# A change to a kernel

A Trainium2 kernel in raw Bass. Each change is traced through the code before it is run; then its result is given, and at the end why.

## The inputs

From the reference program:

~~~python
kernel_name = 'mk_decoder_postln_d1_seqx_r8_3fd1f5'
~~~

The reference program's inputs, by name, type and shape:

~~~text
x: float32 [16, 128, 128]
ctx_1024: float32 [16, 128, 128]
L0_attn_w_qkv: float32 [384, 128]
L0_attn_w_out: float32 [128, 128]
L0_attn_b_out: float32 [128]
L0_xattn_Wq: float32 [128, 8]
L0_xattn_bq: float32 [8]
L0_xattn_Wout: float32 [128, 128]
L0_xattn_bout: float32 [128]
L0_ffn_Wg: float32 [128, 8]
L0_ffn_bg: float32 [8]
L0_ffn_W1: float32 [8, 128, 256]
L0_ffn_b1: float32 [8, 256]
L0_ffn_W2: float32 [8, 256, 128]
L0_ffn_b2: float32 [8, 128]
L0_ffn_gamma: float32 [128]
L0_ffn_beta: float32 [128]
~~~

## The kernel

This version passes the check below. Parts that the changes do not touch are left out, as marked.

~~~python
from contextlib import ExitStack
import concourse.bass as bass
import numpy as np
from concourse import mybir
ALU = mybir.AluOpType
ACT = mybir.ActivationFunctionType
AX_X = mybir.AxisListType.X
F32 = mybir.dt.float32
BF16 = mybir.dt.bfloat16
F32R = mybir.dt.float32r
U32 = mybir.dt.uint32
P = 128
B = 16
S = P
D = P
H, HD = 16, 8
SCALE = HD ** -0.5
QUAD = 4
WIDE = 32
SLOT = 64
PIECES = 6
MROW = PIECES * HD
K_AT = H * SLOT + 2 * HD
STACK = K_AT + H * SLOT
XC = 8
NF = S // 2 + 1
TOPK = int(2 * np.log(256))
E, FF = 8, 256
CH = FF // P
NCH = E * CH
G = 4
GT = B // G
EPS = 1e-5
SELECTED = -1.0e30
QKV = 3 * D + 2 * XC
DEEP = 4
LOADS = ((0, 1), (1, 4), (4, 8), (8, 16))
def constant_tables():
# ... lines 39 to 44 left out
    tables = {
        "rope_cos": np.tile(np.concatenate([cos, cos], 1), (1, 2 * H)),
        "rope_sin": np.tile(np.concatenate([-sin, sin], 1), (1, 2 * H)),
# ... lines 48 to 52 left out
        "expert_no": np.tile(np.arange(E), (P, GT)),
# ... lines 54 to 68 left out
def wait(eng, sem, value):
    if isinstance(value, int) and value <= 0:
        return
    eng.wait_ge(sem, value)
def build_program(nc, a, out):
    with ExitStack() as ctx:
        def sb(name, shape, dt=F32):
            return ctx.enter_context(nc.sbuf_tensor(name, shape, dt))
        def sem(name):
            return ctx.enter_context(nc.semaphore(name))
        score_pair = ctx.enter_context(nc.psum_tensor("score_pair", [P, 1024], F32))
        scoreT_pair = ctx.enter_context(nc.psum_tensor("scoreT_pair", [P, 1024], F32))
        bank = [score_pair[:, 0:512], score_pair[:, 512:1024], scoreT_pair[:, 0:512], scoreT_pair[:, 512:1024]]
        bank += [ctx.enter_context(nc.psum_tensor(f"bank{i}", [P, 512], F32)) for i in range(4, 8)]
        qkv_bank, turn_bank, pv_bank, out_bank = bank[4:8]
# ... lines 84 to 87 left out
        def tab(name, p=P):
            return table[0:p, cols[name][0]:cols[name][1]]
# ... lines 90 to 96 left out
        B_OUT, B_XOUT, GAMMA, BETA = range(4)
# ... lines 98 to 111 left out
        prob = [early[:, i * B * S:(i + 1) * B * S].rearrange("p (i j s) -> p i j s", i=QUAD, j=QUAD) for i in range(2, 4)]
        x_ext = sb("x_ext", [P, B, D + 2 * XC])
        rot = sb("rot", [P, 2, 2 * D])
        qk = sb("qk", [P, 2 * D])
        rest = sb("rest", [P, 2 * D])
        stack = [sb(f"stack{i}", [P, STACK], BF16) for i in range(2)]
        kT = [sb(f"kT{i}", [P, H // 2, S], BF16) for i in range(DEEP)]
        qT = [sb(f"qT{i}", [P, H // 2, S], BF16) for i in range(DEEP)]
# ... lines 120 to 122 left out
        qkv_all = sb("qkv_all", [P, B, QKV])
        v_pad = [sb(f"v_pad{i}", [P, QUAD, QUAD, WIDE]) for i in range(2)]
        rden = sb("rden", [P, S])
        attnT = sb("attnT", [P, S])
        y1 = [sb(f"y1{i}", [P, D + XC]) for i in range(2)]
        st1 = sb("st1", [P, 6])
        mv1 = [sb(f"mv1{i}", [P, 2]) for i in range(2)]
        ve1 = sb("ve1", [P, 1])
        rs1 = [sb(f"rs1{i}", [P, 1]) for i in range(2)]
        x1_all = sb("x1_all", [P, B, D + XC])
        q_all = sb("q_all", [P, B, XC])
        kf = sb("kf", [NF, 2, 2, P])
# ... lines 135 to 189 left out
        res = bass.AP(qkv_all, 0, [[B * QKV, P], [GT * D, G], [D, GT], [1, D]])
        names = """attn_w cross_w rope_tables first_ident late_tables proj_w x_nat late_w b2_blocks ident_cast apart cleared v_cleared b2_clear
            mean_ready col_mean flat_w turned turned_kept folded fold_w fold_b
            qkv qkv_kept rope_prod qk_rot hi rest_ready mid lo k_tr k_T q_tr q_T score maxed max_rows m_tr m_T
            scoreT prob_ready pv v_padded rden_ready attn_T proj xb_ready xe_ready y1_sum y1_stats y1_aggr ve1_ready rs1_ready
            x1_ready x1_biased q_nat
            k_freq kf_ready q_freq spec_sum spec_part lag_ready corr_ready corr_copied topk
# ... lines 197 to 201 left out
            res_ready""".split()
        s = {n: sem(n) for n in names}
        s_x = [sem(f"x_in{i}") for i in range(len(LOADS))]
        s_m = [sem(f"m_in{i}") for i in range(DEEP)]
        def live(n):
            return 0 <= n < B
        def landed(n):
            return n // DEEP + 1
        n_proj_w, n_late, n_stack_clear = 3, 8, 4
        n_rope = cols["rope_sin"][1]
        n_first = cols["ident"][1]
        def apart(dve):
            dve.sem_inc(s["apart"], 1)
        LOGITS_AT, GAP_AT, GATE_AT, MIX_AT, FIRST_CROSS_AT, CROSS_AT, NEXT_MIX_AT = 3, 5, 8, 9, 10, 11, 1
        ALL = slice(0, GT)
        LAST = (slice(0, GT // 2), slice(GT // 2, GT))
# ... lines 218 to 223 left out
        def _(sp):
            sp.dma_start(wqkv[:, 0:3 * D], a["wqkvT"]).then_inc(s["attn_w"], 16)
            load(sp, 0)
            load(sp, 1)
            sp.dma_start(wo[:, 0:D], a["woT"]).then_inc(s["proj_w"], 16)
            for dst, src in ((bias[:, B_OUT, :], a["b_out"]), (bias[:, B_XOUT, :], a["bout"])):
                sp.dma_start(dst, src.partition_broadcast(P)).then_inc(s["proj_w"], 16)
            load(sp, 2)
            late = ((xwo[:, :], a["xwo"]), (gate_w[:, :], a["gate_w"]), (b1[:, :], a["b1"]),
                    (bias[:, GAMMA, :], a["gamma"].partition_broadcast(P)),
                    (bias[:, BETA, :], a["beta"].partition_broadcast(P)),
                    (gate_b[:, :], a["bg"].partition_broadcast(P)))
            def late_weight(i):
                sp.dma_start(*late[i]).then_inc(s["late_w"], 16)
            def b2_block(n):
                sp.wait_ge(s["b2_clear"], 1)
                sp.dma_start(b2d[n * E:(n + 1) * E, n, :], a["b2"]).then_inc(s["b2_blocks"], 16)
            def spread_maxima(n):
                sp.wait_ge(s["m_T"], n + 1)
                for at in (MROW, SLOT + MROW):
                    rows = slice(at, at + H)
                    sp.dma_start(qT[n % DEEP][rows, :, :], mT[rows, :].unsqueeze(1).broadcast_to([H, H // 2, S]))\
                        .then_inc(s_m[n % DEEP], 16)
            for k in range(B + 5):
                if live(k - 4):
                    spread_maxima(k - 4)
                if k - 4 in range(len(late)):
                    late_weight(k - 4)
                if k - 10 in range(GT):
                    b2_block(k - 10)
            def store(g, tiles):
                sp.wait_ge(s["res_ready"], GT * g + tiles.stop)
                sp.dma_start(out[g * GT + tiles.start:g * GT + tiles.stop].rearrange("n s d -> s n d"), res[:, g, tiles, :])\
                    .then_inc(s["stored"], 16)
            for g in range(G - 1):
                store(g, ALL)
            for tiles in LAST:
                store(G - 1, tiles)
            sp.wait_ge(s["stored"], 16 * (G - 1 + len(LAST)))
        def piece(n, q_row, k_row):
            return bass.AP(stack[n % 2], q_row, [[STACK, P], [K_AT + k_row - q_row, 2], [SLOT, H], [1, HD]])
        def heads(ap):
            return ap.rearrange("p (a h d) -> p a h d", a=2, d=HD)
        maxima_slot = qkv_bank[:, QKV:QKV + S // 2].bitcast(BF16)
        turned_slots = turn_bank[:, :].bitcast(BF16).rearrange("p (c s) -> p c s", c=H // 2)
        def maxima_columns(row):
            return bass.AP(mstack, MROW + row, [[P, P], [2, 2], [SLOT, 2], [QUAD, QUAD]])
        @block.gpsimd
        def _(pool):
            for i in range(2):
                pool.memset(bass.AP(stack[i], MROW, [[STACK, P], [SLOT, H], [1, SLOT - MROW]]), 0.0).then_inc(s["cleared"], 1)
                pool.memset(bass.AP(stack[i], K_AT + MROW, [[STACK, P], [SLOT, H], [1, SLOT - MROW]]), 0.0).then_inc(s["cleared"], 1)
            pool.wait_ge(s["cleared"], n_stack_clear)
            for i in range(2):
                own = bass.AP(stack[i], K_AT + MROW, [[STACK, P], [2 * SLOT + 2, H // 2], [SLOT, 2], [1, 2]])
                pool.memset(own, -1.0).then_inc(s["cleared"], 1)
            for i in range(2):
                pool.memset(v_pad[i][:, :, :, :], 0.0).then_inc(s["v_cleared"], 1)
            pool.memset(b2d[:, :, :], 0.0).then_inc(s["b2_clear"], 1)
            def rope_products(n):
                pool.wait_ge(s["qkv_kept"], n + 1)
                wait(pool, s["qk_rot"], n)
                pool.tensor_tensor(rot[:, 0, :], qkv_all[:, n, 0:2 * D], tab("rope_cos"), ALU.mult)\
                    .then_inc(s["rope_prod"], 1)
                pairs = qkv_all[:, n, 0:2 * D].rearrange("p (h a d) -> p h a d", a=2, d=HD // 2)
                turned = rot[:, 1, :].rearrange("p (h a d) -> p h a d", a=2, d=HD // 2)
                sines = tab("rope_sin").rearrange("p (h a d) -> p h a d", a=2, d=HD // 2)
                for a in range(2):
                    pool.tensor_tensor(turned[:, :, a, :], pairs[:, :, 1 - a, :], sines[:, :, a, :], ALU.mult)\
                        .then_inc(s["rope_prod"], 1)
            def rope_sum(n):
                pool.wait_ge(s["rope_prod"], 3 * n + 3)
                wait(pool, s["hi"], n)
                wait(pool, s["rest_ready"], n)
                pool.tensor_tensor(qk[:, :], rot[:, 0, :], rot[:, 1, :], ALU.add).then_inc(s["qk_rot"], 1)
            def remainder(n):
                pool.wait_ge(s["hi"], n + 1)
                wait(pool, s["lo"], n)
                wait(pool, s["mid"], 2 * n)
                pool.tensor_tensor(heads(rest[:, :]), heads(qk[:, :]), piece(n, 2 * HD, 0), ALU.subtract)\
                    .then_inc(s["rest_ready"], 1)
            def third_piece(n):
                pool.wait_ge(s["rest_ready"], n + 1)
                pool.wait_ge(s["mid"], 2 * n + 1)
                pool.tensor_tensor(piece(n, HD, 4 * HD), heads(rest[:, :]), piece(n, 0, 3 * HD),
                                   ALU.subtract).then_inc(s["lo"], 1)
            def inverse_deviation(n):
                pool.wait_ge(s["y1_aggr"], n + 1)
                wait(pool, s["rs1_ready"], n)
                pool.tensor_tensor(ve1[:, :], mv1[n % 2][:, 1:2], tab("eps")[:, 0:1], ALU.add).then_inc(s["ve1_ready"], 1)
                pool.wait_ge(s["ve1_ready"], n + 1)
                wait(pool, s["x1_ready"], n - 1)
                pool.tensor_tensor(rs1[n % 2][:, :], ve1[:, :], tab("minus_half")[:, 0:1], ALU.pow)\
                    .then_inc(s["rs1_ready"], 1)
            def pad_v(n):
                wait(pool, s["pv"], n - 1)
                dst = bass.AP(v_pad[n % 2], 0,
                              [[QUAD * QUAD * WIDE, P], [QUAD * WIDE, QUAD], [WIDE + HD, QUAD], [1, HD]])
                pool.tensor_copy(dst, qkv_all[:, n, 2 * D:3 * D].rearrange("p (j i d) -> p j i d", j=QUAD, i=QUAD))\
                    .then_inc(s["v_padded"], 1)
            def small_columns(n):
                if n == 0:
                    pool.wait_ge(s["fold_b"], 1)
                    pool.wait_ge(s["cross_w"], 32)
                pool.tensor_tensor(x_ext[:, n, D:D + 2 * XC], qkv_all[:, n, 3 * D:QKV], small_b[:, :], ALU.add)\
                    .then_inc(s["xe_ready"], 1)
            def residual(g):
                if g == 0:
                    pool.wait_ge(s["x_nat"], 16)
                    pool.wait_ge(s["proj_w"], 16 * n_proj_w)
                    pool.wait_ge(s["late_tables"], 16)
                rows = x_ext[:, g * GT:(g + 1) * GT, 0:D]
                pool.tensor_tensor(rows, rows, bias[:, B_OUT, :].unsqueeze(1).broadcast_to([P, GT, D]), ALU.add)\
                    .then_inc(s["xb_ready"], 1)
            def cross_residual(g):
                pool.wait_ge(s["x1_ready"], GT * (g + 1))
                pool.tensor_tensor(x1b[:, g, :, :], x1b[:, g, :, :],
                                   bias[:, B_XOUT, :].unsqueeze(1).broadcast_to([P, GT, D]), ALU.add)\
                    .then_inc(s["x1_biased"], 1)
            pool.wait_ge(s["rope_tables"], 16)
            for k in range(B + 8):
                if live(k - 7):
                    inverse_deviation(k - 7)
                if live(k - 1):
                    remainder(k - 1)
                if live(k - 4):
                    if k == 4:
                        pool.wait_ge(s["v_cleared"], 2)
                    pad_v(k - 4)
                if live(k):
                    rope_products(k)
                    rope_sum(k)
                if live(k - 1):
                    third_piece(k - 1)
                if live(k - 2):
                    small_columns(k - 2)
                if k % GT == 0 and k // GT - 1 in range(G):
                    residual(k // GT - 1)
                if k >= 12 and k % GT == 0:
                    cross_residual(k // GT - 3)
            cross_residual(G - 1)
            pool.wait_ge(s["late_w"], 16 * n_late)
            def expand_v(g):
                wait(pool, s["x_out"], g)
                src = vk_all.rearrange("p (g n) c -> p g n c", g=G)[:, g, :, :].unsqueeze(2).broadcast_to([P, GT, H, XC])
                pool.tensor_copy(vx[:, :, :, :], src).then_inc(s["vx_ready"], 1)
# ... lines 370 to 372 left out
                pool.tensor_tensor(ve[:, tiles], mv[:, tiles, 1], tab("eps")[:, 0:w], ALU.add).then_inc(s[ve_ready], 1)
                pool.wait_ge(s[ve_ready], call + 1)
                pool.tensor_tensor(rs[:, tiles], ve[:, tiles], tab("minus_half")[:, 0:w], ALU.pow)\
# ... lines 376 to 382 left out
            def rsqrt3(call, seen, tiles=ALL):
                rsqrt(call, seen, tiles, "y3_aggr", mv3, ve3, "ve3_ready", rs3, "rs3_ready")
            def rsqrt4(call, seen, tiles=ALL):
                rsqrt(call, seen, tiles, "z_aggr", mv4, ve4, "ve4_ready", rs4, "rs4_ready")
# ... lines 387 to 421 left out
        def _(act):
# ... lines 423 to 426 left out
            def background_load(k):
                if k == 0:
                    act.dma_start(x_ext[:, :, 0:D], a["x"].rearrange("b s d -> s b d")).then_inc(s["x_nat"], 16)
                elif k == 1:
                    act.dma_start(table[:, n_first:], a["tables"][:, n_first:]).then_inc(s["late_tables"], 16)
                elif k == 2:
                    load(act, 3)
                elif k == 3:
                    act.dma_start(w1[:, :].rearrange("d (e f) -> d e f", e=E), a["w1"].rearrange("e d f -> d e f"))\
                        .then_inc(s["late_w"], 16)
                elif k == 5:
                    act.dma_start(w2[:, :, :], a["w2"].rearrange("e (c p) d -> p (e c) d", p=P)).then_inc(s["late_w"], 16)
            def keep_qkv(n):
                act.wait_ge(s["qkv"], n + 1)
                act.activation(qkv_all[:, n, :], qkv_bank[:, 0:QKV], ACT.Copy).then_inc(s["qkv_kept"], 1)
            def first_piece(n):
                act.wait_ge(s["qk_rot"], n + 1)
                if n == 0:
                    act.wait_ge(s["cleared"], n_stack_clear + 2)
                wait(act, s["q_tr"], n - 1)
                dst = bass.AP(stack[n % 2], 2 * HD, [[STACK, P], [SLOT, 2 * H], [HD, 3], [1, HD]])
                src = qk[:, :].rearrange("p (h d) -> p h d", d=HD).unsqueeze(2).broadcast_to([P, 2 * H, 3, HD])
                act.activation(dst, src, ACT.Copy).then_inc(s["hi"], 1)
            def second_piece(n):
                act.wait_ge(s["rest_ready"], n + 1)
                act.activation(piece(n, 0, 3 * HD), heads(rest[:, :]), ACT.Copy).then_inc(s["mid"], 1)
                act.activation(piece(n, 5 * HD, 5 * HD), heads(rest[:, :]), ACT.Copy).then_inc(s["mid"], 1)
            def kT_copy(n):
                act.wait_ge(s["k_tr"], n + 1)
                wait(act, s["scoreT"], 2 * (n - DEEP + 1))
                act.activation(kT[n % DEEP][:, :, :], turned_slots, ACT.Copy).then_inc(s["k_T"], 1)
            def softmax_exp(n, u):
                act.wait_ge(s["scoreT"], 2 * n + u + 1)
                wait(act, s["pv"], n - 1)
                act.activation(prob[n % 2][:, 2 * u:2 * u + 2, :, :],
                               scoreT_pair[:, :].rearrange("p (i j s) -> p i j s", i=2, j=QUAD), ACT.Exp, scale=SCALE)\
                    .then_inc(s["prob_ready"], 1)
            def mT_copy(n):
                act.wait_ge(s["m_tr"], n + 1)
                if n >= 1:
                    act.wait_ge(s_m[(n - 1) % DEEP], 32 * landed(n - 1))
                act.activation(mT[:, :], maxima_slot, ACT.Copy).then_inc(s["m_T"], 1)
            def key_spectrum():
                act.wait_ge(s["k_freq"], 1)
                spectrum = qkv_bank[0:NF, 0:2 * P].rearrange("p (a n) -> p a n", a=2)
                act.activation(kf[:, 0, :, :], spectrum, ACT.Copy).then_inc(s["kf_ready"], 1)
                act.activation(kf[:, 1, 0, :], spectrum[:, 1, :], ACT.Copy).then_inc(s["kf_ready"], 1)
                act.activation(kf[:, 1, 1, :], spectrum[:, 0, :], ACT.Copy, scale=-1.0).then_inc(s["kf_ready"], 1)
            for k in range(B + 5):
                if live(k - 1):
                    first_piece(k - 1)
                if live(k - 2):
                    kT_copy(k - 2)
                if live(k):
                    keep_qkv(k)
                background_load(k)
                if live(k - 5):
                    softmax_exp(k - 5, 0)
                if live(k - 4):
                    mT_copy(k - 4)
                if live(k - 5):
                    softmax_exp(k - 5, 1)
                if live(k - 1):
                    second_piece(k - 1)
            key_spectrum()
            act.wait_ge(s["late_w"], 16 * n_late)
            act.activation(w1_part[:, 0, :], w1[:, :], ACT.Copy).then_inc(s["w1_high"], 1)
            act.wait_ge(s["topk"], 2)
            act.activation(expc[:, :], corr[:, :], ACT.Exp, bias=nmax[:, :]).then_inc(s["expc_ready"], 1)
# ... lines 496 to 503 left out
            def exp_gap(g):
                act.wait_ge(s["gap_ready"], g + 1)
                act.activation(egap[:, :], gap[:, :], ACT.Exp).then_inc(s["egap_ready"], 1)
            def gateT_copy(g):
                act.wait_ge(s["gate_tr"], g + 1)
                act.activation(gateT[:, :], out_bank[0:GT * E, 0:P], ACT.Copy).then_inc(s["gateT_ready"], 1)
# ... lines 510 to 532 left out
        def _(pe):
            def qkv(n):
                for i, (first, end) in enumerate(LOADS):
                    if n == first:
                        pe.wait_ge(s_x[i], 32)
                wait(pe, s["qkv_kept"], n)
                wait(pe, s["m_T"], n - 4)
                if n == 0:
                    pe.matmul(qkv_bank[:, 0:3 * D], xT[:, n, :], wqkv[:, 0:3 * D], start=True, stop=True)
                    pe.wait_ge(s["flat_w"], 1)
                    pe.matmul(qkv_bank[:, 3 * D:3 * D + XC], xT[:, n, :], wqkv[:, 3 * D:3 * D + XC], start=True, stop=True)
                else:
                    pe.matmul(qkv_bank[:, 0:3 * D + XC], xT[:, n, :], wqkv[:, :], start=True, stop=True)
                pe.matmul(qkv_bank[:, 3 * D + XC:QKV], cT[:, n, :], xwq[:, :], start=True, stop=True).then_inc(s["qkv"], 1)
            def scores(n, u):
                if u == 0:
                    pe.wait_ge(s["k_T"], n + 1)
                    pe.wait_ge(s["q_T"], n + 1)
                wait(pe, s["maxed"], 2 * n + u)
                for j in range(QUAD):
                    for side in range(2):
                        at = SLOT * side
                        rows = slice(at, at + MROW)
                        mm = pe.matmul(score_pair[:, (QUAD * side + j) * S:(QUAD * side + j + 1) * S], qT[n % DEEP][rows, 2 * j + u, :],
                                       kT[n % DEEP][rows, 2 * j + u, :], start=True, stop=True, tile_position=(at, 0))
                mm.then_inc(s["score"], 1)
            def scoresT(n, u):
                if u == 0:
                    pe.wait_ge(s_m[n % DEEP], 32 * landed(n))
                wait(pe, s["prob_ready"], 2 * n + u)
                for j in range(QUAD):
                    for side in range(2):
                        at = SLOT * side
                        rows = slice(at, at + SLOT)
                        mm = pe.matmul(scoreT_pair[:, (QUAD * side + j) * S:(QUAD * side + j + 1) * S], kT[n % DEEP][rows, 2 * j + u, :],
                                       qT[n % DEEP][rows, 2 * j + u, :], start=True, stop=True, tile_position=(at, 0))
                mm.then_inc(s["scoreT"], 1)
            def transposes(n, at, done):
                for c in range(H // 2):
                    mm = pe.transpose(turned_slots[:, c, :], stack[n % 2][:, at + 2 * c * SLOT:at + 2 * (c + 1) * SLOT], ident16[:, :])
                mm.then_inc(done, 1)
            def k_transposes(n):
                if n == 0:
                    pe.wait_ge(s["ident_cast"], 1)
                pe.wait_ge(s["lo"], n + 1)
                pe.wait_ge(s["mid"], 2 * (n + 1))
                wait(pe, s["q_T"], n)
                transposes(n, K_AT, s["k_tr"])
            def q_transposes(n):
                pe.wait_ge(s["k_T"], n + 1)
                transposes(n, 0, s["q_tr"])
            def maxima_transpose(n):
                pe.wait_ge(s["max_rows"], 2 * (n + 1))
                pe.wait_ge(s["qkv_kept"], min(n + 5, B))
                pe.transpose(maxima_slot, mstack[:, :], ident16[:, :]).then_inc(s["m_tr"], 1)
            def weighted(n):
                if n == 0:
                    pe.wait_ge(s["late_tables"], 16)
                dst = pv_bank
                for i in range(QUAD):
                    if i % 2 == 0:
                        pe.wait_ge(s["prob_ready"], 2 * n + i // 2 + 1)
                    if i == 0:
                        pe.wait_ge(s["v_padded"], n + 1)
                        wait(pe, s["attn_T"], n)
                    for j in range(QUAD):
                        pe.matmul(dst[WIDE * j:WIDE * (j + 1), 0:S], v_pad[n % 2][:, j, i, :], prob[n % 2][:, i, j, :],
                                  start=(i == 0), stop=(i == QUAD - 1), tile_position=(0, WIDE * j),
                                  skip_group_check=True)
                    for j in range(QUAD):
                        mm = pe.matmul(dst[WIDE * j:WIDE * (j + 1), S:2 * S], tab("head_ones")[:, i * WIDE:(i + 1) * WIDE], prob[n % 2][:, i, j, :],
                                       start=False, stop=(i == QUAD - 1), tile_position=(0, WIDE * j),
                                       skip_group_check=True)
                mm.then_inc(s["pv"], 1)
            def project(n):
                if n == 0:
                    pe.wait_ge(s["fold_w"], 1)
                pe.wait_ge(s["attn_T"], n + 1)
                wait(pe, s["y1_sum"], n)
                pe.matmul(out_bank[:, 0:D + XC], attnT[:, :], wo[:, :], start=True, stop=True).then_inc(s["proj"], 1)
            def fold_cross_query():
                pe.wait_ge(s["proj_w"], 16 * n_proj_w)
                pe.wait_ge(s["first_ident"], 16)
                pe.transpose(out_bank[:, D:2 * D], wo[:, 0:D], ident)
                pe.transpose(out_bank[:, 2 * D:3 * D], bias[:, B_OUT, :], ident).then_inc(s["turned"], 1)
                pe.wait_ge(s["turned_kept"], 1)
                pe.matmul(out_bank[:, 3 * D:3 * D + XC], turned_w[:, 0, :], wqkv[:, 3 * D:3 * D + XC], start=True, stop=True)
                pe.matmul(out_bank[:, 3 * D + XC:QKV], turned_w[:, 1, :], wqkv[:, 3 * D:3 * D + XC], start=True, stop=True)\
                    .then_inc(s["folded"], 1)
            dft = tab("dft")
            def spectrum(dst, src, done):
                pe.matmul(dst[0:NF, 0:P], dft[:, 0:NF], src, start=True, stop=True)
                pe.matmul(dst[0:NF, P:2 * P], dft[:, NF:2 * NF], src, start=True, stop=True).then_inc(s[done], 1)
            def key_spectrum():
                pe.wait_ge(s["xe_ready"], B)
                pe.wait_ge(s["m_T"], B)
                spectrum(qkv_bank, vk_all, "k_freq")
            pe.wait_ge(s["mean_ready"], 1)
            pe.wait_ge(s["cross_w"], 32)
            pe.matmul(out_bank[:, 0:XC], mean_w[:, :], xwq[:, :], start=True, stop=True).then_inc(s["col_mean"], 1)
            pe.wait_ge(s["attn_w"], 16)
            for k in range(B + 6):
                if live(k - 4):
                    scores(k - 4, 1)
                if live(k - 2):
                    k_transposes(k - 2)
                if live(k):
                    qkv(k)
                if k == 1:
                    fold_cross_query()
                if live(k - 5):
                    scoresT(k - 5, 0)
                if live(k - 3):
                    scores(k - 3, 0)
                if live(k - 4):
                    maxima_transpose(k - 4)
                if live(k - 2):
                    q_transposes(k - 2)
                if live(k - 5):
                    scoresT(k - 5, 1)
                if live(k - 6):
                    project(k - 6)
                if live(k - 5):
                    weighted(k - 5)
                if k == B + 4:
                    key_spectrum()
            pe.wait_ge(s["q_nat"], 1)
# ... lines 660 to 689 left out
            def gate_transpose(g):
                pe.wait_ge(s["gate_ready"], g + 1)
                pe.transpose(out_bank[0:GT * E, 0:P], gate_now[:, :], ident).then_inc(s["gate_tr"], 1)
# ... lines 693 to 761 left out
        def _(dve):
            def maxima(n, u):
                dve.wait_ge(s["score"], 2 * n + u + 1)
                if u == 0:
                    wait(dve, s["max_rows"], 2 * n)
                dve.tensor_reduce(rowmax[:, H // 2 * u:H // 2 * (u + 1)],
                                  score_pair[:, :].rearrange("p (r t) -> p r t", t=S), AX_X, ALU.max).then_inc(s["maxed"], 1)
            def pieces_of_maxima(n):
                dve.wait_ge(s["maxed"], 2 * (n + 1))
                wait(dve, s["m_tr"], n)
                rows = rowmax[:, :].rearrange("p (u a j) -> p u a j", u=2, a=2)
                dve.tensor_copy(maxima_columns(0), rows).then_inc(s["max_rows"], 1)
                dve.wait_ge(s["max_rows"], 2 * n + 1)
                dve.tensor_tensor(maxima_columns(1), rows, maxima_columns(0), ALU.subtract).then_inc(s["max_rows"], 1)
            def qT_copy(n):
                dve.wait_ge(s["q_tr"], n + 1)
                wait(dve, s["scoreT"], 2 * (n - DEEP + 1))
                dve.tensor_copy(qT[n % DEEP][:, :, :], turned_slots).then_inc(s["q_T"], 1)
            def divide(n):
                dve.wait_ge(s["pv"], n + 1)
                dve.reciprocal(rden[:, :], pv_bank[:, S:2 * S]).then_inc(s["rden_ready"], 1)
                dve.wait_ge(s["rden_ready"], n + 1)
                wait(dve, s["proj"], n)
                dve.tensor_tensor(attnT[:, :], pv_bank[:, 0:S], rden[:, :], ALU.mult).then_inc(s["attn_T"], 1)
            def residual_statistics(n):
                dve.wait_ge(s["proj"], n + 1)
                dve.wait_ge(s["xb_ready"], n // GT + 1)
                dve.wait_ge(s["xe_ready"], n + 1)
                dve.tensor_tensor(y1[n % 2][:, :], out_bank[:, 0:D + XC], x_ext[:, n, 0:D + XC], ALU.add).then_inc(s["y1_sum"], 1)
                dve.wait_ge(s["y1_sum"], n + 1)
                dve.bn_stats(st1[:, :], y1[n % 2][:, 0:D]).then_inc(s["y1_stats"], 1)
                dve.wait_ge(s["y1_stats"], n + 1)
                apart(dve)
                dve.bn_aggr(mv1[n % 2][:, :], st1[:, :]).then_inc(s["y1_aggr"], 1)
            def normal_rows(n):
                dve.wait_ge(s["rs1_ready"], n + 1)
                dve.tensor_scalar(x1_all[:, n, :], y1[n % 2][:, :], mv1[n % 2][:, 0:1], rs1[n % 2][:, :],
                                  ALU.subtract, ALU.mult).then_inc(s["x1_ready"], 1)
            def cross_queries():
                dve.wait_ge(s["x1_ready"], B)
                dve.tensor_tensor(q_all[:, :, :], x1_all[:, :, D:D + XC], xbq.unsqueeze(1).broadcast_to([P, B, XC]), ALU.add)\
                    .then_inc(s["q_nat"], 1)
            def fold_cross_query():
                dve.wait_ge(s["turned"], 1)
                dve.tensor_copy(turned_w[:, :, :], out_bank[:, D:3 * D].rearrange("p (a e) -> p a e", a=2)).then_inc(s["turned_kept"], 1)
                dve.wait_ge(s["folded"], 1)
                dve.tensor_copy(wo[:, D:D + XC], out_bank[:, 3 * D:3 * D + XC]).then_inc(s["fold_w"], 1)
                dve.tensor_copy(small_b[:, 0:XC], out_bank[:, 3 * D + XC:QKV]).then_inc(s["fold_b"], 1)
# ... lines 810 to 813 left out
                .then_inc(s["flat_w"], 1)
            dve.wait_ge(s["first_ident"], 16)
            dve.tensor_copy(ident16[:, :], ident).then_inc(s["ident_cast"], 1)
            fold_cross_query()
            for k in range(B + 8):
                if live(k - 4):
                    maxima(k - 4, 1)
                    pieces_of_maxima(k - 4)
                if live(k - 7):
                    normal_rows(k - 7)
                if live(k - 6):
                    divide(k - 6)
                if live(k - 2):
                    qT_copy(k - 2)
                if live(k - 3):
                    maxima(k - 3, 0)
                if live(k - 6):
                    residual_statistics(k - 6)
            cross_queries()
            dve.wait_ge(s["late_w"], 16 * n_late)
            dve.wait_ge(s["q_freq"], 1)
# ... lines 835 to 896 left out
            ROUTE = 17
# ... lines 898 to 1033 left out
def kernel(x, ctx_1024, L0_attn_w_qkv, L0_attn_w_out, L0_attn_b_out, L0_xattn_Wq, L0_xattn_bq, L0_xattn_Wout,
# ... lines 1035 to 1048 left out
    a = {name: nc.dram_tensor(f"in_{name}", v.shape, mybir.dt.from_np(v.dtype), kind="ExternalInput").ap()
         for name, v in arrays.items()}
    out = nc.dram_tensor("out", (B, S, D), F32, kind="ExternalOutput").ap()
# ... lines 1052 to 1055 left out
~~~

## The check

Each version is built for the chip and then run in the instruction-level simulator with its race detector on. The run must end, and the outputs must be finite and agree with the reference within bounds. A version can fail by a data race, a semaphore race, a deadlock, NaN or inf, wrong values, a read of memory that it has not written, or a refusal by the build. The simulator fills memory that was never written with NaN and refuses most reads of bytes that still belong to an earlier tile.

## Change 1, to the kernel above

~~~diff
--- before.py
+++ after.py
@@ -124,11 +124,11 @@
         v_pad = [sb(f"v_pad{i}", [P, QUAD, QUAD, WIDE]) for i in range(2)]
         rden = sb("rden", [P, S])
         attnT = sb("attnT", [P, S])
-        y1 = [sb(f"y1{i}", [P, D + XC]) for i in range(2)]
+        y1 = [sb(f"y1{i}", [P, D + XC]) for i in range(DEEP)]
         st1 = sb("st1", [P, 6])
-        mv1 = [sb(f"mv1{i}", [P, 2]) for i in range(2)]
+        mv1 = [sb(f"mv1{i}", [P, 2]) for i in range(DEEP)]
         ve1 = sb("ve1", [P, 1])
-        rs1 = [sb(f"rs1{i}", [P, 1]) for i in range(2)]
+        rs1 = [sb(f"rs1{i}", [P, 1]) for i in range(DEEP)]
         x1_all = sb("x1_all", [P, B, D + XC])
         q_all = sb("q_all", [P, B, XC])
         kf = sb("kf", [NF, 2, 2, P])
@@ -190,7 +190,7 @@
         res = bass.AP(qkv_all, 0, [[B * QKV, P], [GT * D, G], [D, GT], [1, D]])
         names = """attn_w cross_w rope_tables first_ident late_tables proj_w x_nat late_w b2_blocks ident_cast apart cleared v_cleared b2_clear
             mean_ready col_mean flat_w turned turned_kept folded fold_w fold_b
-            qkv qkv_kept rope_prod qk_rot hi rest_ready mid lo k_tr k_T q_tr q_T score maxed max_rows m_tr m_T
+            qkv qkv_kept rope_prod qk_rot hi rest_ready mid mid_copy lo k_tr k_T score maxed max_rows m_tr m_T
             scoreT prob_ready pv v_padded rden_ready attn_T proj xb_ready xe_ready y1_sum y1_stats y1_aggr ve1_ready rs1_ready
             x1_ready x1_biased q_nat
             k_freq kf_ready q_freq spec_sum spec_part lag_ready corr_ready corr_copied topk
@@ -202,6 +202,7 @@
             res_ready""".split()
         s = {n: sem(n) for n in names}
         s_x = [sem(f"x_in{i}") for i in range(len(LOADS))]
+        s_qT = [sem(f"qT_in{i}") for i in range(DEEP)]
         s_m = [sem(f"m_in{i}") for i in range(DEEP)]
         def live(n):
             return 0 <= n < B
@@ -238,6 +239,11 @@
             def b2_block(n):
                 sp.wait_ge(s["b2_clear"], 1)
                 sp.dma_start(b2d[n * E:(n + 1) * E, n, :], a["b2"]).then_inc(s["b2_blocks"], 16)
+            def q_transpose(n):
+                wait(sp, s["scoreT"], 2 * (n - DEEP + 1))
+                sp.wait_ge(s["mid_copy"], n + 1)
+                sp.wait_ge(s["lo"], n + 1)
+                sp.dma_start_transpose(out=qT[n % DEEP][:, :, :], in_=stack[n % 2][:, 0:H * SLOT]).then_inc(s_qT[n % DEEP], 16)
             def spread_maxima(n):
                 sp.wait_ge(s["m_T"], n + 1)
                 for at in (MROW, SLOT + MROW):
@@ -245,6 +251,8 @@
                     sp.dma_start(qT[n % DEEP][rows, :, :], mT[rows, :].unsqueeze(1).broadcast_to([H, H // 2, S]))\
                         .then_inc(s_m[n % DEEP], 16)
             for k in range(B + 5):
+                if live(k - 2):
+                    q_transpose(k - 2)
                 if live(k - 4):
                     spread_maxima(k - 4)
                 if k - 4 in range(len(late)):
@@ -268,6 +276,33 @@
         turned_slots = turn_bank[:, :].bitcast(BF16).rearrange("p (c s) -> p c s", c=H // 2)
         def maxima_columns(row):
             return bass.AP(mstack, MROW + row, [[P, P], [2, 2], [SLOT, 2], [QUAD, QUAD]])
+        def rope_products(eng, n):
+            eng.wait_ge(s["qkv_kept"], n + 1)
+            wait(eng, s["qk_rot"], n)
+            eng.tensor_tensor(rot[:, 0, :], qkv_all[:, n, 0:2 * D], tab("rope_cos"), ALU.mult)\
+                .then_inc(s["rope_prod"], 1)
+            pairs = qkv_all[:, n, 0:2 * D].rearrange("p (h a d) -> p h a d", a=2, d=HD // 2)
+            turned = rot[:, 1, :].rearrange("p (h a d) -> p h a d", a=2, d=HD // 2)
+            sines = tab("rope_sin").rearrange("p (h a d) -> p h a d", a=2, d=HD // 2)
+            for a in range(2):
+                eng.tensor_tensor(turned[:, :, a, :], pairs[:, :, 1 - a, :], sines[:, :, a, :], ALU.mult)\
+                    .then_inc(s["rope_prod"], 1)
+        def rope_sum(eng, n):
+            eng.wait_ge(s["rope_prod"], 3 * n + 3)
+            wait(eng, s["hi"], n)
+            wait(eng, s["rest_ready"], n)
+            eng.tensor_tensor(qk[:, :], rot[:, 0, :], rot[:, 1, :], ALU.add).then_inc(s["qk_rot"], 1)
+        def remainder(eng, n):
+            eng.wait_ge(s["hi"], n + 1)
+            wait(eng, s["lo"], n)
+            wait(eng, s["mid_copy"], n)
+            eng.tensor_tensor(heads(rest[:, :]), heads(qk[:, :]), piece(n, 2 * HD, 0), ALU.subtract)\
+                .then_inc(s["rest_ready"], 1)
+        def third_piece(eng, n):
+            eng.wait_ge(s["rest_ready"], n + 1)
+            eng.wait_ge(s["mid"], n + 1)
+            eng.tensor_tensor(piece(n, HD, 4 * HD), heads(rest[:, :]), piece(n, 0, 3 * HD),
+                               ALU.subtract).then_inc(s["lo"], 1)
         @block.gpsimd
         def _(pool):
             for i in range(2):
@@ -280,40 +315,13 @@
             for i in range(2):
                 pool.memset(v_pad[i][:, :, :, :], 0.0).then_inc(s["v_cleared"], 1)
             pool.memset(b2d[:, :, :], 0.0).then_inc(s["b2_clear"], 1)
-            def rope_products(n):
-                pool.wait_ge(s["qkv_kept"], n + 1)
-                wait(pool, s["qk_rot"], n)
-                pool.tensor_tensor(rot[:, 0, :], qkv_all[:, n, 0:2 * D], tab("rope_cos"), ALU.mult)\
-                    .then_inc(s["rope_prod"], 1)
-                pairs = qkv_all[:, n, 0:2 * D].rearrange("p (h a d) -> p h a d", a=2, d=HD // 2)
-                turned = rot[:, 1, :].rearrange("p (h a d) -> p h a d", a=2, d=HD // 2)
-                sines = tab("rope_sin").rearrange("p (h a d) -> p h a d", a=2, d=HD // 2)
-                for a in range(2):
-                    pool.tensor_tensor(turned[:, :, a, :], pairs[:, :, 1 - a, :], sines[:, :, a, :], ALU.mult)\
-                        .then_inc(s["rope_prod"], 1)
-            def rope_sum(n):
-                pool.wait_ge(s["rope_prod"], 3 * n + 3)
-                wait(pool, s["hi"], n)
-                wait(pool, s["rest_ready"], n)
-                pool.tensor_tensor(qk[:, :], rot[:, 0, :], rot[:, 1, :], ALU.add).then_inc(s["qk_rot"], 1)
-            def remainder(n):
-                pool.wait_ge(s["hi"], n + 1)
-                wait(pool, s["lo"], n)
-                wait(pool, s["mid"], 2 * n)
-                pool.tensor_tensor(heads(rest[:, :]), heads(qk[:, :]), piece(n, 2 * HD, 0), ALU.subtract)\
-                    .then_inc(s["rest_ready"], 1)
-            def third_piece(n):
-                pool.wait_ge(s["rest_ready"], n + 1)
-                pool.wait_ge(s["mid"], 2 * n + 1)
-                pool.tensor_tensor(piece(n, HD, 4 * HD), heads(rest[:, :]), piece(n, 0, 3 * HD),
-                                   ALU.subtract).then_inc(s["lo"], 1)
             def inverse_deviation(n):
                 pool.wait_ge(s["y1_aggr"], n + 1)
                 wait(pool, s["rs1_ready"], n)
-                pool.tensor_tensor(ve1[:, :], mv1[n % 2][:, 1:2], tab("eps")[:, 0:1], ALU.add).then_inc(s["ve1_ready"], 1)
+                pool.tensor_tensor(ve1[:, :], mv1[n % DEEP][:, 1:2], tab("eps")[:, 0:1], ALU.add).then_inc(s["ve1_ready"], 1)
                 pool.wait_ge(s["ve1_ready"], n + 1)
-                wait(pool, s["x1_ready"], n - 1)
-                pool.tensor_tensor(rs1[n % 2][:, :], ve1[:, :], tab("minus_half")[:, 0:1], ALU.pow)\
+                wait(pool, s["x1_ready"], n - DEEP + 1)
+                pool.tensor_tensor(rs1[n % DEEP][:, :], ve1[:, :], tab("minus_half")[:, 0:1], ALU.pow)\
                     .then_inc(s["rs1_ready"], 1)
             def pad_v(n):
                 wait(pool, s["pv"], n - 1)
@@ -341,27 +349,27 @@
                                    bias[:, B_XOUT, :].unsqueeze(1).broadcast_to([P, GT, D]), ALU.add)\
                     .then_inc(s["x1_biased"], 1)
             pool.wait_ge(s["rope_tables"], 16)
-            for k in range(B + 8):
-                if live(k - 7):
-                    inverse_deviation(k - 7)
-                if live(k - 1):
-                    remainder(k - 1)
+            for k in range(B + 9):
+                if live(k - 1) and k > 1:
+                    rope_sum(pool, k - 1)
+                if live(k) and k > 0:
+                    rope_products(pool, k)
+                if live(k - 1) and k > 1:
+                    remainder(pool, k - 1)
+                if live(k - 4):
+                    small_columns(k - 4)
+                if live(k - 8):
+                    inverse_deviation(k - 8)
                 if live(k - 4):
                     if k == 4:
                         pool.wait_ge(s["v_cleared"], 2)
                     pad_v(k - 4)
-                if live(k):
-                    rope_products(k)
-                    rope_sum(k)
-                if live(k - 1):
-                    third_piece(k - 1)
-                if live(k - 2):
-                    small_columns(k - 2)
-                if k % GT == 0 and k // GT - 1 in range(G):
+                if live(k - 1) and k > 1:
+                    third_piece(pool, k - 1)
+                if k % GT == 1 and k // GT - 1 in range(G):
                     residual(k // GT - 1)
-                if k >= 12 and k % GT == 0:
-                    cross_residual(k // GT - 3)
-            cross_residual(G - 1)
+            for g in range(G):
+                cross_residual(g)
             pool.wait_ge(s["late_w"], 16 * n_late)
             def expand_v(g):
                 wait(pool, s["x_out"], g)
@@ -443,14 +451,17 @@
                 act.wait_ge(s["qk_rot"], n + 1)
                 if n == 0:
                     act.wait_ge(s["cleared"], n_stack_clear + 2)
-                wait(act, s["q_tr"], n - 1)
+                wait(act, s["k_tr"], n - 1)
+                if n >= 2:
+                    act.wait_ge(s_qT[(n - 2) % DEEP], 16 * landed(n - 2))
                 dst = bass.AP(stack[n % 2], 2 * HD, [[STACK, P], [SLOT, 2 * H], [HD, 3], [1, HD]])
                 src = qk[:, :].rearrange("p (h d) -> p h d", d=HD).unsqueeze(2).broadcast_to([P, 2 * H, 3, HD])
                 act.activation(dst, src, ACT.Copy).then_inc(s["hi"], 1)
             def second_piece(n):
                 act.wait_ge(s["rest_ready"], n + 1)
                 act.activation(piece(n, 0, 3 * HD), heads(rest[:, :]), ACT.Copy).then_inc(s["mid"], 1)
-                act.activation(piece(n, 5 * HD, 5 * HD), heads(rest[:, :]), ACT.Copy).then_inc(s["mid"], 1)
+            def second_copy(n):
+                act.activation(piece(n, 5 * HD, 5 * HD), heads(rest[:, :]), ACT.Copy).then_inc(s["mid_copy"], 1)
             def kT_copy(n):
                 act.wait_ge(s["k_tr"], n + 1)
                 wait(act, s["scoreT"], 2 * (n - DEEP + 1))
@@ -473,19 +484,21 @@
                 act.activation(kf[:, 1, 0, :], spectrum[:, 1, :], ACT.Copy).then_inc(s["kf_ready"], 1)
                 act.activation(kf[:, 1, 1, :], spectrum[:, 0, :], ACT.Copy, scale=-1.0).then_inc(s["kf_ready"], 1)
             for k in range(B + 5):
+                if live(k - 5):
+                    softmax_exp(k - 5, 0)
+                if live(k - 2):
+                    second_copy(k - 2)
+                if live(k - 4):
+                    mT_copy(k - 4)
+                if live(k):
+                    keep_qkv(k)
+                background_load(k)
+                if live(k - 5):
+                    softmax_exp(k - 5, 1)
                 if live(k - 1):
                     first_piece(k - 1)
                 if live(k - 2):
                     kT_copy(k - 2)
-                if live(k):
-                    keep_qkv(k)
-                background_load(k)
-                if live(k - 5):
-                    softmax_exp(k - 5, 0)
-                if live(k - 4):
-                    mT_copy(k - 4)
-                if live(k - 5):
-                    softmax_exp(k - 5, 1)
                 if live(k - 1):
                     second_piece(k - 1)
             key_spectrum()
@@ -547,7 +560,7 @@
             def scores(n, u):
                 if u == 0:
                     pe.wait_ge(s["k_T"], n + 1)
-                    pe.wait_ge(s["q_T"], n + 1)
+                    pe.wait_ge(s_qT[n % DEEP], 16 * landed(n))
                 wait(pe, s["maxed"], 2 * n + u)
                 for j in range(QUAD):
                     for side in range(2):
@@ -575,35 +588,31 @@
                 if n == 0:
                     pe.wait_ge(s["ident_cast"], 1)
                 pe.wait_ge(s["lo"], n + 1)
-                pe.wait_ge(s["mid"], 2 * (n + 1))
-                wait(pe, s["q_T"], n)
+                pe.wait_ge(s["mid_copy"], n + 1)
+                wait(pe, s["k_T"], n)
                 transposes(n, K_AT, s["k_tr"])
-            def q_transposes(n):
-                pe.wait_ge(s["k_T"], n + 1)
-                transposes(n, 0, s["q_tr"])
             def maxima_transpose(n):
                 pe.wait_ge(s["max_rows"], 2 * (n + 1))
                 pe.wait_ge(s["qkv_kept"], min(n + 5, B))
                 pe.transpose(maxima_slot, mstack[:, :], ident16[:, :]).then_inc(s["m_tr"], 1)
-            def weighted(n):
-                if n == 0:
+            def weighted(n, u):
+                if n == 0 and u == 0:
                     pe.wait_ge(s["late_tables"], 16)
-                dst = pv_bank
-                for i in range(QUAD):
-                    if i % 2 == 0:
-                        pe.wait_ge(s["prob_ready"], 2 * n + i // 2 + 1)
-                    if i == 0:
-                        pe.wait_ge(s["v_padded"], n + 1)
-                        wait(pe, s["attn_T"], n)
+                pe.wait_ge(s["prob_ready"], 2 * n + u + 1)
+                if u == 0:
+                    pe.wait_ge(s["v_padded"], n + 1)
+                    wait(pe, s["attn_T"], n)
+                for i in range(2 * u, 2 * u + 2):
                     for j in range(QUAD):
-                        pe.matmul(dst[WIDE * j:WIDE * (j + 1), 0:S], v_pad[n % 2][:, j, i, :], prob[n % 2][:, i, j, :],
+                        pe.matmul(pv_bank[WIDE * j:WIDE * (j + 1), 0:S], v_pad[n % 2][:, j, i, :], prob[n % 2][:, i, j, :],
                                   start=(i == 0), stop=(i == QUAD - 1), tile_position=(0, WIDE * j),
                                   skip_group_check=True)
                     for j in range(QUAD):
-                        mm = pe.matmul(dst[WIDE * j:WIDE * (j + 1), S:2 * S], tab("head_ones")[:, i * WIDE:(i + 1) * WIDE], prob[n % 2][:, i, j, :],
+                        mm = pe.matmul(pv_bank[WIDE * j:WIDE * (j + 1), S:2 * S], tab("head_ones")[:, i * WIDE:(i + 1) * WIDE], prob[n % 2][:, i, j, :],
                                        start=False, stop=(i == QUAD - 1), tile_position=(0, WIDE * j),
                                        skip_group_check=True)
-                mm.then_inc(s["pv"], 1)
+                if u == 1:
+                    mm.then_inc(s["pv"], 1)
             def project(n):
                 if n == 0:
                     pe.wait_ge(s["fold_w"], 1)
@@ -632,28 +641,28 @@
             pe.matmul(out_bank[:, 0:XC], mean_w[:, :], xwq[:, :], start=True, stop=True).then_inc(s["col_mean"], 1)
             pe.wait_ge(s["attn_w"], 16)
             for k in range(B + 6):
+                if live(k - 5):
+                    scoresT(k - 5, 0)
+                if live(k):
+                    qkv(k)
                 if live(k - 4):
-                    scores(k - 4, 1)
+                    maxima_transpose(k - 4)
+                if live(k - 3):
+                    scores(k - 3, 0)
+                if live(k - 5):
+                    scoresT(k - 5, 1)
                 if live(k - 2):
                     k_transposes(k - 2)
-                if live(k):
-                    qkv(k)
-                if k == 1:
+                if k == 2:
                     fold_cross_query()
-                if live(k - 5):
-                    scoresT(k - 5, 0)
-                if live(k - 3):
-                    scores(k - 3, 0)
-                if live(k - 4):
-                    maxima_transpose(k - 4)
-                if live(k - 2):
-                    q_transposes(k - 2)
-                if live(k - 5):
-                    scoresT(k - 5, 1)
                 if live(k - 6):
                     project(k - 6)
                 if live(k - 5):
-                    weighted(k - 5)
+                    weighted(k - 5, 0)
+                if live(k - 3):
+                    scores(k - 3, 1)
+                if live(k - 5):
+                    weighted(k - 5, 1)
                 if k == B + 4:
                     key_spectrum()
             pe.wait_ge(s["q_nat"], 1)
@@ -773,29 +782,29 @@
                 dve.tensor_copy(maxima_columns(0), rows).then_inc(s["max_rows"], 1)
                 dve.wait_ge(s["max_rows"], 2 * n + 1)
                 dve.tensor_tensor(maxima_columns(1), rows, maxima_columns(0), ALU.subtract).then_inc(s["max_rows"], 1)
-            def qT_copy(n):
-                dve.wait_ge(s["q_tr"], n + 1)
-                wait(dve, s["scoreT"], 2 * (n - DEEP + 1))
-                dve.tensor_copy(qT[n % DEEP][:, :, :], turned_slots).then_inc(s["q_T"], 1)
-            def divide(n):
+            def reciprocal(n):
                 dve.wait_ge(s["pv"], n + 1)
                 dve.reciprocal(rden[:, :], pv_bank[:, S:2 * S]).then_inc(s["rden_ready"], 1)
+            def divide(n):
                 dve.wait_ge(s["rden_ready"], n + 1)
                 wait(dve, s["proj"], n)
                 dve.tensor_tensor(attnT[:, :], pv_bank[:, 0:S], rden[:, :], ALU.mult).then_inc(s["attn_T"], 1)
-            def residual_statistics(n):
+            def residual_sum(n):
                 dve.wait_ge(s["proj"], n + 1)
                 dve.wait_ge(s["xb_ready"], n // GT + 1)
                 dve.wait_ge(s["xe_ready"], n + 1)
-                dve.tensor_tensor(y1[n % 2][:, :], out_bank[:, 0:D + XC], x_ext[:, n, 0:D + XC], ALU.add).then_inc(s["y1_sum"], 1)
+                wait(dve, s["x1_ready"], n - DEEP + 1)
+                dve.tensor_tensor(y1[n % DEEP][:, :], out_bank[:, 0:D + XC], x_ext[:, n, 0:D + XC], ALU.add).then_inc(s["y1_sum"], 1)
+            def statistics_of_rows(n):
                 dve.wait_ge(s["y1_sum"], n + 1)
-                dve.bn_stats(st1[:, :], y1[n % 2][:, 0:D]).then_inc(s["y1_stats"], 1)
+                dve.bn_stats(st1[:, :], y1[n % DEEP][:, 0:D]).then_inc(s["y1_stats"], 1)
+            def mean_and_variance(n):
                 dve.wait_ge(s["y1_stats"], n + 1)
                 apart(dve)
-                dve.bn_aggr(mv1[n % 2][:, :], st1[:, :]).then_inc(s["y1_aggr"], 1)
+                dve.bn_aggr(mv1[n % DEEP][:, :], st1[:, :]).then_inc(s["y1_aggr"], 1)
             def normal_rows(n):
                 dve.wait_ge(s["rs1_ready"], n + 1)
-                dve.tensor_scalar(x1_all[:, n, :], y1[n % 2][:, :], mv1[n % 2][:, 0:1], rs1[n % 2][:, :],
+                dve.tensor_scalar(x1_all[:, n, :], y1[n % DEEP][:, :], mv1[n % DEEP][:, 0:1], rs1[n % DEEP][:, :],
                                   ALU.subtract, ALU.mult).then_inc(s["x1_ready"], 1)
             def cross_queries():
                 dve.wait_ge(s["x1_ready"], B)
@@ -814,21 +823,29 @@
                 .then_inc(s["flat_w"], 1)
             dve.wait_ge(s["first_ident"], 16)
             dve.tensor_copy(ident16[:, :], ident).then_inc(s["ident_cast"], 1)
+            dve.wait_ge(s["rope_tables"], 16)
+            rope_products(dve, 0)
+            rope_sum(dve, 0)
+            remainder(dve, 0)
+            third_piece(dve, 0)
             fold_cross_query()
-            for k in range(B + 8):
+            for k in range(B + 10):
+                if live(k - 10):
+                    normal_rows(k - 10)
+                if live(k - 7):
+                    residual_sum(k - 7)
+                    statistics_of_rows(k - 7)
                 if live(k - 4):
                     maxima(k - 4, 1)
                     pieces_of_maxima(k - 4)
+                if live(k - 6):
+                    reciprocal(k - 6)
                 if live(k - 7):
-                    normal_rows(k - 7)
+                    mean_and_variance(k - 7)
                 if live(k - 6):
                     divide(k - 6)
-                if live(k - 2):
-                    qT_copy(k - 2)
                 if live(k - 3):
                     maxima(k - 3, 0)
-                if live(k - 6):
-                    residual_statistics(k - 6)
             cross_queries()
             dve.wait_ge(s["late_w"], 16 * n_late)
             dve.wait_ge(s["q_freq"], 1)
~~~

### Trace

1. The diff in order.
- `y1`, `mv1`, `rs1` grow from 2 to DEEP=4 buffers.
- Names: `q_tr` and `q_T` go, `mid_copy` comes; `s_qT[0..3]` are new.
- SP: new `q_transpose(n)`, a DMA transpose of `stack[n % 2][:, 0:1024]` into `qT[n % 4]`, issued at trip k=n+2.
- The rope functions take an engine; `remainder` waits `mid_copy`, `third_piece` waits `mid` n+1.
- Pool: indices modulo 4, a reordered loop, `small_columns` and `inverse_deviation` later, all `cross_residual` after the loop.
- ACT: `first_piece` waits `k_tr` and `s_qT`; `second_copy` is split off; the loop is reordered.
- PE: `scores` waits `s_qT`; `q_transposes` goes; `weighted` is halved; the loop is reordered; the fold moves to k=2.
- DVE: `qT_copy` goes, the statistics are split, rope for n=0 runs here, the loop is reordered.

2. Rotating statistics. `residual_sum(n)` does `wait(dve, s["x1_ready"], n - DEEP + 1)`. For n=4 this is 1, so `normal_rows(0)` has read `y1[0]`. On DVE, `normal_rows(k - 10)` precedes `residual_sum(k - 7)`: trip 11 runs n=1 and then n=4. The wait for 1 was met by trip 10. Growth is about 1.1 KiB per partition. This closes at that wait.

3. Is the DMA transpose legal and ordered? The source is bf16, 128 partitions by 1024 columns; the destination is SBUF, 8 blocks of 128; the queue is SP. The Trainium skill's page on DMA asks for HWDGE, a 2-byte dtype, a partition count that is a multiple of 16 and an SBUF destination, all of which hold. It also warns of two transposing streams in flight together; only SP issues printed transposes.
Source bytes: q columns 0, HD, 2-4 HD and 5 HD come from `second_piece`, `third_piece`, `first_piece` and `second_copy`, covered by `sp.wait_ge(s["mid_copy"], n + 1)` and `sp.wait_ge(s["lo"], n + 1)`. The rest comes from the memsets, behind `cleared` 6 in `first_piece(0)`.
Destination reuse: n=4 waits `scoreT` 2, which is both halves of tile 0. Closed.

4. Can `s_qT` be met by the wrong increments? Slot 0 takes 16 at n=0 and 16 at n=4. The n=4 issue waits `scoreT` 2, and PE's `scores(0, 0)` with its wait of 16 lies before that. `first_piece(2)` also waits slot 0 at 16, and `q_transpose(4)` needs `mid_copy` 5, from an ACT instruction later than `first_piece(2)`. Closed.

5. Two engines now write the rope semaphores. DVE raises `rope_prod` to 3 and `qk_rot` to 1. Pool's `rope_products(1)` waits `qk_rot` 1 before its own increments. `rope_sum(1)` waits `rope_prod` 6, `hi` 1, `rest_ready` 1; `remainder(1)` waits `lo` 1 and `mid_copy` 1. Is `rest` overwritten while `second_copy(0)` reads it? `wait(eng, s["mid_copy"], n)` closes that.

6. First trips.
- PE k=0: `qkv(0)` needs `flat_w`, which DVE raises before its rope calls.
- ACT k=0: `keep_qkv(0)` gives `qkv_kept` 1. DVE then makes `qk_rot` 1.
- PE k=1: `qkv(1)`. ACT k=1: `keep_qkv(1)`, `first_piece(0)` (`hi` 1), then `second_piece(0)` after DVE's remainder (`mid` 1). DVE's `third_piece(0)` gives `lo` 1.
- ACT k=2: `second_copy(0)` gives `mid_copy` 1; `keep_qkv(2)` follows PE's `qkv(2)`.
- PE k=2: `k_transposes(0)` finds `lo` 1 and `mid_copy` 1, then the fold, answered by DVE. ACT goes on with `first_piece(1)` after Pool's `rope_sum(1)`, `kT_copy(0)` and `second_piece(1)`.
The start advances.

7. Trip 3. ACT: `second_copy(1)`, `keep_qkv(3)` (`qkv_kept` 4), `first_piece(2)`, `kT_copy(1)`, `second_piece(2)`. PE: `qkv(3)`, `scores(0, 0)` after `k_T` 1 and `s_qT[0]` 16, `k_transposes(1)`, then `scores(0, 1)` after `maxed` 1, which DVE's `maxima(0, 0)` gives at k=3. This also advances.

8. Trip 4 on ACT. The order is `second_copy(2)`, `mT_copy(0)`, `keep_qkv(4)`. `mT_copy(0)` opens with `act.wait_ge(s["m_tr"], n + 1)`, that is `m_tr` 1. Can it be met before `keep_qkv(4)`? The printed increment of `m_tr` is in `maxima_transpose`. PE at k=4 runs `qkv(4)`, which finds `qkv_kept` 4, and then `maxima_transpose(0)`. DVE supplies `max_rows` 2 at its k=4. The next line is `pe.wait_ge(s["qkv_kept"], min(n + 5, B))`, unchanged: min(5, 16) = 5.

9. Where does the fifth `qkv_kept` come from? `keep_qkv(n)` adds one per n; after ACT trips 0 to 3 the count is 4. The fifth is `keep_qkv(4)`, which now stands behind `mT_copy(0)` in ACT's stream. So ACT waits for `m_tr` 1, PE waits for `qkv_kept` 5, and each increment lies behind the other's wait. In the earlier ACT order `keep_qkv(k)` stood ahead of `mT_copy(k - 4)`, so a count of 5 was there. The Trainium skill's page on PSUM calls ScalarE's queue strict FIFO, so `keep_qkv(4)` does not pass the blocked copy. No timing opens the cycle.

10. Correction to any reading by which `qkv(4)` completing is enough: it raises `qkv` to 5, not `qkv_kept`. The wait protects `maxima_slot`, in the same bank as the qkv results, so it names the evacuation. The lines left out at the head of the ACT block precede the loop, and nothing printed outside `keep_qkv` raises this semaphore.

11. Remaining places.
- `weighted` keeps its accumulation order; `wait(pe, s["attn_T"], n)` still precedes `start` at i=0.
- PE's `k_transposes(n)` now waits `k_T` n, which frees the turn bank.
- SP at k=4 issues `q_transpose(2)`, then `spread_maxima(0)` waits for `m_T` 1, which never comes.
- DVE passes its trip 4 into later waits on `score` that PE cannot satisfy.

12. Weighing. The transpose, the split rope and the rotating buffers all close at the waits named, and no earlier unordered access appears in trips 0 to 3. The cycle at trip 4 between `mT_copy(0)` and `maxima_transpose(0)` is certain on every schedule. The forecast is a hang with ACT on `m_tr` and PE on `qkv_kept`.

Verdict before the run: it deadlocks (chance of passing: 3 in 100).

### Result

The version deadlocked.

~~~text
DeadlockException: Deadlock detected!
simulate(): machine quiescent with 9 timeline(s) still parked — deadlock:
  Core 0: PE waits for ACT, ACT waits for PE.
  The program has branches, so an instruction said to be still to come may never run.
  Core 0: PE is stuck at I-1361 (Matmult, kernel.py:597): qkv_kept (Sem123) is 4 and must be >= 5. ACT I-821 (Activation, kernel.py:449) would add 1, but comes 1 instruction after I-819, where ACT is stuck; 11 more instructions would add to it.
  Core 0: ACT is stuck at I-819 (Activation, kernel.py:479): m_tr (Sem136) is 0 and must be >= 1. PE I-1361 (Matmult, kernel.py:597) would add 1, but PE is stuck at it; 15 more instructions would add to it.
  Core 0: SP is stuck at I-72 (DMACopy, kernel.py:251): m_T (Sem137) is 0 and must be >= 1. ACT I-819 (Activation, kernel.py:479) would add 1, but ACT is stuck at it; 15 more instructions would add to it.
  Core 0: PL is stuck at I-250 (EventSemaphore, just before kernel.py:282): qkv_kept (Sem123) is 4 and must be >= 5. ACT I-821 (Activation, kernel.py:449) would add 1, but comes 1 instruction after I-819, where ACT is stuck; 11 more instructions would add to it.
  Core 0: DVE is stuck at I-3461 (EventSemaphore, just before kernel.py:776): score (Sem133) is 2 and must be >= 3. PE I-1372 (Matmult, kernel.py:569) would add 1, but comes 9 instructions after I-1361, where PE 
~~~

## Trying a fix

Step 9 found this cycle: ACT I-819 is `mT_copy(0)` on `m_tr` 0 of 1, and PE I-1361 is `maxima_transpose(0)` on `qkv_kept` 4 of 5. The repair puts `keep_qkv(k)` ahead of `mT_copy(k - 4)`, leaving the PSUM guard whole.

~~~diff
--- before.py
+++ after.py
@@ -489,8 +489,8 @@
                 if live(k - 2):
                     second_copy(k - 2)
+                if live(k):
+                    keep_qkv(k)
                 if live(k - 4):
                     mT_copy(k - 4)
-                if live(k):
-                    keep_qkv(k)
                 background_load(k)
                 if live(k - 5):
~~~

`keep_qkv(k)` needs only `qkv(k)`, whose wait for `m_T` k - 4 is met by ACT's previous trip. `qkv_kept` then reaches k + 1 before `mT_copy(k - 4)`, so PE can transpose. `qkv(k + 1)` still waits for that copy through `m_T`. No semaphore or memory is added. The remaining risk is hidden behind the hang: the values of the DMA transpose and the later trips, whose printed waits recount as satisfiable. Chance of passing: 82 in 100.

The patched version passed the check.

The run confirms that the swap cures the fault (not run on a chip): every guard on `qkv_bank` stays as printed, and later trips, the DMA transpose and the rotating buffers pass too. It adds no wait. It gives up only the new order of two neighbouring ACT calls, so `mT_copy(k - 4)` again stands behind `keep_qkv(k)`; the rest of the reordering stays. The printed code shows no second place to mend.

## Why change 1 failed

The rule: on an in-order engine, a wait cannot depend on that engine's own later instruction. In the first kernel `keep_qkv(k)` stood ahead of `mT_copy(k - 4)`, and the look-ahead of the transpose's wait was needed because `maxima_slot` lies in `qkv_bank`. The Trainium skill gives ScalarE a strict FIFO and lists unsatisfiable semaphore waits as a cause of hangs, so a chip would be expected to hang too (not run).

The trace in hindsight. The forecast was right. Steps 8 and 9 decided it and hold. Step 11's stalls on SP (`m_T`) and DVE (`score`) are confirmed; the message adds Pool on `qkv_kept` 5, which the step did not list. One detail of step 11 is false: DVE does not pass its trip 4. The `score` count of 3 is the wait of `maxima(1, 0)`, the last call of that trip, so DVE parks inside it. The first run stopped at trip 4 and settled nothing about later trips; the patched version keeps the DMA transpose, the split rope and the rotating buffers, and it passed the check.

To carry over. When an engine's loop is reordered, recount every other engine's wait on a semaphore that this loop raises, above all waits with a look-ahead such as `n + 5`, and confirm the raising instruction still precedes whatever waits on the waiter.
